# A change to a kernel

A Trainium2 kernel in raw Bass. Each change is traced through the code before it is run; then its result is given, and at the end why.

## The inputs

From the reference program:

~~~python
kernel_name = 'mk_adj_resnorm_d4_adj_r2_c228e2'
~~~

The reference program's inputs, by name, type and shape:

~~~text
x: float32 [4096, 64]
adj: int32 [4096, 4096]
L0_gnn_entity_embs: float32 [4096, 64]
L0_gnn_W: float32 [64, 64]
L0_gnn_a: float32 [128, 1]
L1_gnn_W: float32 [64, 64]
L1_gnn_a: float32 [128, 1]
L2_gnn_a: float32 [128, 1]
L3_gnn_a: float32 [128, 1]
~~~

## The kernel

This version passes the check below. Parts that the changes do not touch are left out, as marked.

~~~python
import math
from contextlib import ExitStack
import concourse.bass as bass
from concourse import mybir
ALU = mybir.AluOpType
ACT = mybir.ActivationFunctionType
AX = mybir.AxisListType
F32 = mybir.dt.float32
BF16 = mybir.dt.bfloat16
U8 = mybir.dt.uint8
I32 = mybir.dt.int32
U16 = mybir.dt.uint16
F8 = mybir.dt.float8e4
RMAX = bass.bass_isa.ReduceOp.max
P = 128
SLOPE = (0.2, 0.2, 0.01, 0.2)
# ... lines 17 to 22 left out
KS = 64
LEVEL = 6.75
RANGE = KS * STEP
MAX_SQUARES = 1e8
GUARD = 33.0
# ... lines 28 to 38 stand in the diff
NONE_AT = (7, 7, 5)
BOTH_AT = (7, 7, 6)
NATURAL_AT = 1
ROWS_AT = (24, 25, 26, 27)
# ... lines 43 to 48 left out
def build(nc, x, adj, ent, W0, a0, W1, a1, a2, a3, out):
    N, F = x.shape
    NB = N // P
    SB = 4
    NS = NB // SB
    CW = SB * P
    F1 = F + 1
    RING = 4
    URING = 8
# ... lines 58 to 61 left out
    TR = 4
# ... lines 63 to 65 left out
    NT = NB // SB
    ctx = ExitStack()
    with ctx:
# ... lines 69 to 77 left out
        identf = sb("identf", [P, P], F32)
        negb = sb("negb", [P, P], BF16)
        onesf = sb("onesf", [P, P], F32)
# ... lines 81 to 89 left out
        scol = sb("scol", [P, NB], F32)
        dcol = sb("dcol", [P, NB], F32)
        ycol = sb("ycol", [P, NB], F32)
# ... lines 93 to 95 left out
        drow = sb("drow", [P, N], F32)
        nat = sb("nat", [P, 2, SB, N], BF16)
        ring = sb("ring", [P, 4 * SB * CW], F32)
        rmax = sb("rmax", [P, SB, NCH], F32)
        sm = sb("sm", [P, 8, SB], F32)
        diag = sb("diag", [P, 4, SB, P], F32)
        stg = sb("stg", [P, 2, NB, CW], U8)
        numF = sb("numF", [P, 2 * CW], F32)
        bins = sb("bins", [P, CW], BF16)
        both = sb("both", [KS, CW], BF16)
        fold = sb("fold", [P, F], F32)
        foldb = sb("foldb", [P, F], BF16)
        onesb = sb("onesb", [KS, P], BF16)
# ... lines 109 to 113 left out
        warep = sb("warep", [F, P], F32)
        steps = sb("steps", [P, KS], F32)
        empty = sb("empty", [KS, NS], F32)
        lev = sb("lev", [P, 8], F32)
# ... lines 118 to 124 left out
        rcol = sb("rcol", [P, NB], F32)
        exps = ring[:, :].rearrange("p (r k i) -> p r k i", r=4, k=SB)
        U = ring[:, 0:4096].rearrange("p (r i) -> p r i", r=URING)
# ... lines 128 to 133 left out
        numT = numF[0:F1, 0:CW]
        ent_t = ring[:, 4096:6144].rearrange("p (b f) -> p b f", f=F)
        x_t = ring[:, 6144:8192].rearrange("p (b f) -> p b f", f=F)
        xT = [diag[0:F, c].rearrange("p k j -> p (k j)") for c in range(SB)]
        VW = [nat[:, 1, k].bitcast(F32).rearrange("p (b f) -> p b f", f=F) for k in range(2)]
        MT = sb("MT", [F, 2 * F], F32)
        EF = sb("EF", [P, 2, F1], F32)
        T = nat[:, 0].rearrange("p k j -> p (k j)").bitcast(F32).rearrange("p (t i) -> p t i", t=TR)
        VD = nat[:, 1, 2, 0:2048].bitcast(F32).rearrange("p (b f) -> p b f", f=32)
        IND = nat[:, 1, 2, 2048:4096].rearrange("p (b k) -> p b k", k=KS)
        N16 = [nat[:, 0, k].rearrange("p (q j) -> p q j", j=NB) for k in range(SB)]
        N8 = [nat[:, 0, k].bitcast(U8).rearrange("p (q j) -> p q j", j=2 * NB)[:, :, 0:NB] for k in range(SB)]
        NW = [nat[:, 0, k].bitcast(F32).rearrange("p (q t) -> p t q", t=2 * NT) for k in range(SB)]
        M = [stg[:, m].rearrange("p b i -> p (b i)") for m in range(2)]
        MW = [M[m].bitcast(U16).rearrange("p (t i) -> p t i", t=NT) for m in range(2)]
        MB = [M[m].rearrange("p (t i k) -> p t i k", t=NT, k=SB) for m in range(2)]
        M8 = [M[m].bitcast(F8).rearrange("p (t i k) -> p t i k", t=NT, k=SB) for m in range(2)]
# ... lines 151 to 154 left out
        accp = [ps("accp0"), ps("accp1")]
# ... lines 156 to 159 left out
        x_loaded = sem("x_loaded")
# ... lines 161 to 164 left out
        adj_v = adj.rearrange("(p b) j -> b p j", b=NB)
        nat_j = nat[:, :, :, :].rearrange("p h k (j b) -> p h k b j", b=NB)
        drow_b = drow[:, :].rearrange("p (j b) -> p b j", b=NB)
# ... lines 168 to 171 left out
        mask_t = maskT.rearrange("p (t i) -> p t i", t=NT)
        path = {n: sem(n) for n in (
            "diag_d", "drow_mm", "drow_ok", "cs_mm", "cs_ok", "mr_mm", "mr_ok",
            "binned", "diag_ok", "rows_mm", "rows_ev", "rows_ok", "turned", "saved", "stored0", "stored1",
            "w_full", "u_full", "p_full", "acc_full", "numt_ok", "nat_mm", "agg_ok")}
        L = [path | {n: sem(f"{n}_{l}") for n in (
            "ext_ready", "ext_all", "elu_in", "elu_out", "left", "go") + tuple(
# ... lines 179 to 185 stand in the diff
            "choice", "recips", "summed", "scaled", "activated", "squared", "normed",
            "d_ready", "q_ready", "w_ready", "vw_ready", "s_ready", "r_ready", "diags", "row_mm", "row_ok",
            "tiles", "used", "num_ok", "turned_mm", "turned_ok", "half_out") + tuple(
                f"mask{i}" for i in range(MR))}
# ... lines 190 to 209 left out
        def _(sp):
# ... lines 211 to 214 left out
            sp.dma_start(x_t, x_v).then_inc(x_loaded, 16)
            def general(l):
                S = L[l]
                for half in range(2):
                    sp.sem_inc(S[f"stored{half}"], 16)
                with sp.Fori(0, N - 2 * CW + 1, 2 * CW) as i0:
                    for half in range(2):
                        sp.wait_ge(S["saved"], i0 + (half + 1) * CW)
                        sp.dma_start(mask_v[:, :, bass.ds(i0 + half * CW, CW)], stg[:, half]).then_inc(
                            S[f"stored{half}"], 16)
                for half in range(2):
                    sp.wait_ge(S[f"stored{half}"], 16 + 16 * NS // 2)
# ... lines 227 to 231 left out
            def mask_load(n):
                g, t = n // NT, n % NT
                at = HALF * SB * (g % 2)
                sp.dma_start(mring[n % MR], mask_t[:, t, at:at + HALF * SB]).then_inc(C[f"mask{n % MR}"], 16)
            def fast():
                sp.wait_ge(Z["stored1"], 16 * NS // 2)
                sp.wait_ge(Z["y_full"], NB * NS)
                for n in range(2, STEPS * NT):
# ... lines 240 to 242 left out
            def others():
                for u in range(2):
                    sp.wait_ge(C[f"mask{u}"], 16)
                sp.wait_ge(Z["stored1"], 16 * NS // 2)
# ... lines 247 to 254 left out
            for s in range(NS):
                sp.wait_ge(Z["evacuated"], 2 * SB * (s + 1))
                sp.dma_start(mask_t[:, :, CW * SB * s:CW * SB * (s + 1)],
                             M[s % 2].rearrange("p (t i) -> p t i", t=NT)).then_inc(Z[f"stored{s % 2}"], 16)
            sp.wait_ge(Z["stored0"], 16 * NS // 2)
            sp.wait_ge(Z["stored1"], 16 * (NS // 2 - 1))
            sp.wait_ge(Z["y_full"], NB * (NS - 1))
            sp.wait_ge(Z["counted"], NS - 1)
# ... lines 263 to 265 left out
            for half in range(2):
                sp.wait_ge(C["half_out"], half + 1)
                b = slice(HB * half, HB * half + HB)
# ... lines 269 to 271 left out
        def _(pool):
            def adj_load(s, k):
                pool.dma_start(nat[:, 0, k, :], adj_v[s * SB + k]).then_inc(Z[f"adj{k}"], 16)
            nc.gpsimd.memset(VD[:, :, :], 0.0).then_inc(Z["zeroed"], 1)
# ... lines 276 to 285 stand in the diff
                    for k in range(SB):
                        pool.dma_start(nat[:, half, k, :], adj_v[s * SB + k]).then_inc(
                            S[f"landed{half * SB + k}"], 16)
                load(0, 0)
                load(1, 1)
                with pool.Fori(1, NS // 2) as J:
                    pool.wait_ge(S["turned"], J * 2 * NB - NB)
                    load(J * 2, 0)
                    pool.wait_ge(S["turned"], J * 2 * NB)
# ... lines 295 to 299 left out
            def others():
                for l in range(LAYERS):
                    extremes(l)
                    general(l)
                    pool.drain().then_inc(L[l]["left"], 1)
                    if l + 1 < LAYERS:
                        pool.wait_ge(L[l]["go"], 1)
# ... lines 307 to 319 stand in the diff
        def _(pe):
            pe.wait_ge(setup_dve, 1)
            pe.wait_ge(loaded0, 32)
            nc.tensor.matmul(Wp[3][0:F, 0:F], wmat[:, 0, :], identf[0:F, 0:F], start=True,
# ... lines 324 to 328 left out
            def colsums(l):
                S = L[l]
                V = h[src(l)]
                e = E[:, 1 if l == 1 else 0, :]
                for b in range(NB):
                    mm = nc.tensor.matmul(accp[0][0:F1, 0:P], V[:, b, :], onesf[:, :], start=(b == 0), stop=(b == NB - 1))
                mm.then_inc(S["cs_mm"], 1)
                pe.wait_ge(S["cs_ok"], 1)
                nc.tensor.matmul(accp[0][:, 0:F1], colsum[:, :], e, start=True, stop=True).then_inc(S["mr_mm"], 1)
            def row_product(m):
                pe.wait_ge(C["diags"], m + 1)
                if m >= 2:
                    pe.wait_ge(C["row_ok"], m - 1)
                nc.tensor.matmul(rowp[m % 2][:, :], onesf[:, :], diag[:, m % SB], start=True,
                                 stop=True).then_inc(C["row_mm"], 1)
            def tile(g, b):
# ... lines 345 to 349 left out
                for c in range(SB):
                    a = F * (c % 2)
                    mm = nc.tensor.matmul(Wp[2 * (g % 2) + c // 2][a:a + F, :], values[:, b, :],
                                          T[:, n % TR, CW * c:CW * c + CW], start=(b == 0), stop=(b == NB - 1))
                mm.then_inc(C["used"], 1)
            def natural(g):
                e = 1 if 1 + g // 2 == 1 else 0
                pe.wait_ge(C["num_ok"], 2 * g + 2)
                for c in range(SB):
# ... lines 359 to 361 left out
                    a = F * (c % 2)
                    for k in range(SB):
                        at = CW * (c // 2) + P * k
                        mm = nc.tensor.matmul(accp[c % 2][:, F1 * k:F1 * k + F1],
# ... lines 366 to 372 stand in the diff
                            pe.wait_ge(Z["agg_ok"], NS - 1 + g)
                        tile(g, b)
                        if g == 0 and b == 1:
                            natural0(NS - 1)
                        if g and b == NATURAL_AT:
                            natural(g - 1)
                        if g + 2 < STEPS + 1 and b in ROWS_AT:
                            row_product(SB * (g + 1) + ROWS_AT.index(b))
# ... lines 381 to 389 left out
            def general(l):
                S = L[l]
                V = h[src(l)]
                e = E[:, 1 if l == 1 else 0, :]
                for c in range(N // CW):
# ... lines 395 to 397 left out
                    nc.tensor.matmul(rowp[c % 2][:, :], onesf[:, :], diag[:, c % SB], start=True, stop=True).then_inc(
                        S["drow_mm"], 1)
                colsums(l)
                def row_products(s):
                    pe.wait_ge(S["diag_ok"], s + 1)
                    for q in range(2):
                        nc.tensor.matmul(rowp[q][:, :], onesf[:, :], diag[:, q], start=True, stop=True).then_inc(
                            S["rows_mm"], 1)
                def turn(s, half, t, first=False):
                    if t == 0:
                        pe.wait_ge(S["binned"], s * SB + SB)
                    if not (first and t < RING):
                        pe.wait_ge(S["u_full"], s * NB + t - RING + 1)
                    for k in range(SB):
                        mm = nc.tensor.matmul(Wp[t % RING][:, P * k:P * k + P], nat_j[:, half, k, t, :],
                                              negb[:, :], start=(k == 0), stop=True, skip_group_check=True)
                    mm.then_inc(S["turned"], 1)
                def add_rows(s, half, t):
                    if t == 0:
                        pe.wait_ge(S["rows_ok"], s + 1)
                    pe.wait_ge(S["saved"], (s * NB + t + 1) * (CW // NB))
                    nc.tensor.matmul(Wp[t % RING][:, :], picks[:, :], s2rows[:, half, :], start=False,
                                     stop=True, skip_group_check=True).then_inc(S["w_full"], 1)
                def sum_values(s, half, b):
                    pe.wait_ge(S["p_full"], s * NB + b + 1)
                    mm = nc.tensor.matmul(accp[half][0:F1, :], V[:, b, :], U[:, b % URING, :], start=(b == 0),
                                          stop=(b == NB - 1))
                    if b == NB - 1:
                        mm.then_inc(S["acc_full"], 1)
                def natural(s, bank):
                    pe.wait_ge(S["numt_ok"], s + 1)
                    for k in range(SB):
                        mm = nc.tensor.matmul(bank[:, F1 * k:F1 * k + F1], numT[:, P * k:P * k + P], e,
                                              start=True, stop=True)
                    mm.then_inc(S["nat_mm"], 1)
# ... lines 433 to 464 left out
                with pe.Fori(0, NS // 2 - 1) as J:
                    super_block(J * 2 + 1, 1)
                    super_block(J * 2 + 2, 0)
                super_block(NS - 1, 1, last=True)
                natural(NS - 1, accp[0])
# ... lines 470 to 487 stand in the diff
                    pe.wait_ge(loaded, 16 * 4)
                    nc.tensor.matmul(Wp[3][0:F, 0:F], wmat[:, 1, :], identf[0:F, 0:F], start=True,
                                     stop=True).then_inc(setup_pe, 1)
                    return
                pe.wait_ge(setup_dve, 3)
                for l in range(LAYERS):
                    for t in range(2):
                        n = 2 * l + t
                        nc.tensor.matmul(Wp[2][:, F * n:F * n + F], arep[:, n, :],
                                         wt[:, l, :] if l < 2 else identf[0:F, 0:F], start=True, stop=True)
                for m in range(2):
                    mm = nc.tensor.matmul(Wp[3][:, F * m:F * m + F], MT[:, :],
                                          wmat[:, 1, :] if m else identf[0:F, 0:F], start=True, stop=True)
                mm.then_inc(setup_pe, 1)
            def turn0(s, k):
                pe.wait_ge(Z["binned"], SB * s + k + 1)
                for m in range(2):
                    n = 2 * (SB * s + k) + m
                    if n >= 2:
                        pe.wait_ge(Z["evacuated"], n - 1)
                    for t in range(SB):
                        mm = nc.tensor.transpose(rowp[m][:, P * t:P * t + P], NW[k][:, SB * m + t, :], identf[:, :])
                    mm.then_inc(Z["turned"], 1)
            def count(s):
# ... lines 512 to 534 stand in the diff
                if t == 0 and s == 0:
                    pe.wait_ge(Z["values_ready"], 1)
                if t == 0 and s == 1:
                    pe.wait_ge(setup_dve, 4)
                if t == 0 and s >= 2:
                    pe.wait_ge(Z["agg_ok"], s - 1)
                pe.wait_ge(Z["e_full"], SB * (n + 1))
                num, den = Wp[2 * (s % 2)], Wp[2 * (s % 2) + 1]
                for k in range(SB):
                    a = F * (k % 2)
                    nc.tensor.matmul(num[a:a + F, :], VW[0][:, SB * t + k, :], exps[:, n % 4, k, :],
                                     start=(t == 0 and k < 2), stop=(t == NT - 1 and k >= 2))
                for k in range(SB):
                    mm = nc.tensor.matmul(den[32 * k:32 * k + 32, :], VD[:, SB * t + k, :], exps[:, n % 4, k, :],
                                          start=(t == 0), stop=(t == NT - 1))
                mm.then_inc(Z["t_used"], 1)
            def natural0(s):
                pe.wait_ge(Z["num_ok"], 2 * s + 2)
                bank = Wp[2 * (s % 2)]
                for k in range(SB):
                    nc.tensor.matmul(bank[:, F1 * k:F1 * k + F], numF[:, P * k:P * k + P], fold[:, :],
                                     start=True, stop=True)
                    mm = nc.tensor.matmul(bank[:, F1 * k + F:F1 * k + F1], numF[:, CW + P * k:CW + P * k + P],
                                          pick4[:, :], start=True, stop=True)
                mm.then_inc(Z["nat_mm"], 1)
# ... lines 560 to 570 stand in the diff
                levels(0)
                turns = {NT * s + k + TURN_FROM[min(s, 2)]: (s + 1, k) for s in range(NS - 1) for k in range(SB)}
                for s in range(NS):
                    more, at = s + 1 < NS, COUNT_AT[min(s, 2)]
                    for t in range(NT):
                        if NT * s + t in turns:
                            turn0(*turns[NT * s + t])
# ... lines 578 to 581 left out
                            natural0(s - 1)
                        if more and t == at:
                            count(s + 1)
                        if more and t == at + 1:
# ... lines 586 to 593 stand in the diff
        @block.scalar
        def _(act):
            for l, a in ((1, a1), (2, a2), (3, a3)):
                act.dma_start(acol[:, l, :], a.rearrange("(t f) o -> f (t o)", t=2),
                              allow_slow_non_contiguous=True).then_inc(loaded, 16)
            act.dma_start(wmat[:, 1, :], W1).then_inc(loaded, 16)
            def colsums(l):
                S = L[l]
                act.wait_ge(S["cs_mm"], 1)
                nc.scalar.activation(colsum[:, :], accp[0][0:F1, 0:P], ACT.Copy).then_inc(S["cs_ok"], 1)
                act.wait_ge(S["mr_mm"], 1)
                nc.scalar.activation(meanrow[:, :], accp[0][:, 0:F1], ACT.Copy).then_inc(S["mr_ok"], 1)
            def blocks(half, one):
                for b in range(HB * half, HB * half + HB):
                    one(slice(b, b + 1))
            def negative_exp(f):
                l, half = parts(f)
                B = slice(HB * half, HB * half + HB)
                act.wait_ge(C["recips"], f + 1)
                nc.scalar.activation(tmp[:, B, 0:F], tmp[:, B, 0:F], ACT.Exp)
                act.drain().then_inc(C["activated"], 1)
            def close(f):
                l, half = parts(f)
                B = slice(HB * half, HB * half + HB)
# ... lines 618 to 624 stand in the diff
                    for c in range(SB):
                        act.wait_ge(C["turned_mm"], SB * g + c + 1)
                        s0 = SB * (SB * half + c)
                        nc.scalar.activation(agg[:, s0:s0 + SB, :], accp[c % 2][:, 0:SB * F1].rearrange(
                            "p (k f) -> p k f", k=SB), ACT.Copy).then_inc(C["turned_ok"], 1)
# ... lines 630 to 633 left out
                else:
                    act.wait_ge(C["recips"], f + 1)
                    if OUTPUT[l] == ELU:
                        blocks(half, lambda b: nc.scalar.activation(Z[:, b, 0:F], A[:, b, 0:F], ACT.Relu,
                                                                    scale=fst[:, 1, b]))
                        act.drain()
                        nc.scalar.activation(Z[:, B, 0:F], Z[:, B, 0:F], ACT.Exp, scale=-1.0)
                    func = ACT.Copy if OUTPUT[l] == NONE else ACT.Relu
                    blocks(half, lambda b: nc.scalar.activation(A[:, b, 0:F], A[:, b, 0:F], func,
                                                                scale=fst[:, 0, b]))
                    act.drain().then_inc(C["activated"], 1)
                act.wait_ge(C["summed"], f + 1)
                blocks(half, lambda b: nc.scalar.activation(Z[:, b, 0:F], A[:, b, 0:F], ACT.Square,
                                                            bias=fst[:, 3, b], accum_out=fst[:, 4, b]))
                act.drain()
                nc.scalar.activation(fst[:, 6, B], fst[:, 4, B], ACT.Ln, scale=1.0 / F, bias=eps[:, 0:1])
                act.drain()
                nc.scalar.activation(fst[:, 7, B], fst[:, 6, B], ACT.Exp, scale=-0.5)
                act.drain().then_inc(C["squared"], 1)
                act.wait_ge(C["scaled"], f)
                blocks(half, lambda b: nc.scalar.activation(h[dst(l)][:, b, 0:F], A[:, b, 0:F], ACT.Identity,
                                                            scale=fst[:, 7, b], bias=fst[:, 8, b]))
# ... lines 656 to 660 left out
            def column_weights(f):
                l, half = parts(f)
                B = slice(HB * half, HB * half + HB)
                slope = SLOPE[l + 1]
                act.wait_ge(C["d_ready"], f + 1)
                nc.scalar.activation(qcol[:, (l + 1) % 2, B], dless[:, B], ACT.Exp, scale=1.0 - slope).then_inc(
                    C["q_ready"], 1)
                nc.scalar.activation(wcol[:, B], dless[:, B], ACT.Exp, scale=slope)
                act.drain().then_inc(C["w_ready"], 1)
            def row_weights(f):
                l, half = parts(f)
                Z = tmp
                B = slice(HB * half, HB * half + HB)
                act.wait_ge(C["s_ready"], f + 1)
                if f:
                    blocks(half, lambda b: nc.scalar.activation(Z[:, b, 0:F], Z[:, b, 0:F], ACT.Copy,
                                                                accum_out=scol[:, b]))
                    act.drain()
                    nc.scalar.activation(scol[:, B], scol[:, B], ACT.Relu, bias=bound[:, 0, l:l + 1])
                    act.drain()
                nc.scalar.activation(rcol[:, B], scol[:, B], ACT.Exp, scale=SLOPE[l + 1] - 1.0)
# ... lines 682 to 685 left out
            def row(f, c):
                half, m = f % 2, SB * f + c
                act.wait_ge(C["row_mm"], m + 1)
                at = CW * (SB * half + c)
                nc.scalar.activation(drow[:, at:at + CW], rowp[m % 2][:, :], ACT.Copy).then_inc(C["row_ok"], 1)
            def prepare(f):
# ... lines 692 to 699 left out
                for c in range(SB):
                    for k in range(SB):
                        b = HB * half + SB * c + k
                        mm = nc.scalar.activation(diag[:, c, k, :], identf[:, :], ACT.Copy, scale=rcol[:, b:b + 1])
                    mm.then_inc(C["diags"], 1)
# ... lines 705 to 719 left out
            def exp_of_negative(l):
                S = L[l]
                if OUTPUT[l] == ELU:
                    act.wait_ge(S["elu_in"], 1)
                    nc.scalar.activation(tmp[:, :, 0:F], tmp[:, :, 0:F], ACT.Exp).then_inc(S["elu_out"], 1)
            def general(l):
                S = L[l]
                for c in range(N // CW):
                    act.wait_ge(S["drow_mm"], c + 1)
                    nc.scalar.activation(drow_b[:, SB * c:SB * c + SB, :],
                                         rowp[c % 2][:, :].rearrange("p (b j) -> p b j", b=SB), ACT.Copy).then_inc(
                        S["drow_ok"], 1)
                colsums(l)
                def save(s, half, use, t):
                    if t == 0:
                        act.wait_ge(S[f"stored{half}"], use * 16 + 16)
                    act.wait_ge(S["turned"], s * NB + t + 1)
                    nc.scalar.activation(stg[:, half, t, :], Wp[t % RING][:, :], ACT.Relu,
                                         bias=1.0).then_inc(S["saved"], CW // NB)
                def exponential(s, b):
                    act.wait_ge(S["u_full"], s * NB + b + 1)
                    nc.scalar.activation(U[:, b % URING, :], U[:, b % URING, :], ACT.Exp,
                                         bias=dcol[:, b:b + 1]).then_inc(S["p_full"], 1)
                def evacuate_rows(s, half):
                    act.wait_ge(S["rows_mm"], 2 * s + 1)
                    nc.scalar.activation(s2hi[:, half, :], rowp[0][0:65, :], ACT.Copy).then_inc(S["rows_ev"], 1)
                    nc.scalar.activation(s2rows[0:1, half, :], rowp[0][0:1, :], ACT.Copy).then_inc(S["rows_ev"], 1)
                    act.wait_ge(S["rows_mm"], 2 * s + 2)
                    nc.scalar.activation(xrow[:, half, :], rowp[1][:, :], ACT.Copy).then_inc(S["rows_ev"], 1)
                def sums(s, half):
                    act.wait_ge(S["acc_full"], s + 1)
                    nc.scalar.activation(numT[:, :], accp[half][0:F1, :], ACT.Copy).then_inc(S["numt_ok"], 1)
                def turned_sums(s, bank):
                    act.wait_ge(S["nat_mm"], s + 1)
                    nc.scalar.activation(agg[:, bass.ts(s, SB), :],
                                         bank[:, 0:SB * F1].rearrange("p (k f) -> p k f", k=SB),
                                         ACT.Copy).then_inc(S["agg_ok"], 1)
# ... lines 757 to 774 left out
                with act.Fori(0, NS // 2 - 1) as J:
                    super_block(J * 2 + 1, 1, J)
                    super_block(J * 2 + 2, 0, J + 1)
                super_block(NS - 1, 1, NS // 2 - 1, last=True)
                sums(NS - 1, 1)
# ... lines 780 to 799 stand in the diff
                    act.wait_ge(Z["y_full"], NB * (s - 1))
                for m in range(2):
                    act.wait_ge(Z["turned"], 2 * (SB * s + k) + m + 1)
                    nc.scalar.activation(MW[s % 2][:, SB * m:SB * m + SB, 2 * P * k:2 * P * k + 2 * P],
                                         rowp[m][:, :].bitcast(U16).rearrange("p (t i) -> p t i", t=SB),
# ... lines 805 to 811 stand in the diff
                                     accum_out=empty[:, s:s + 1]).then_inc(Z["bins"], 1)
            def sums_out(s):
                if s:
                    act.wait_ge(Z["nat_mm"], s)
                act.wait_ge(Z["t_used"], NT * (s + 1))
                for m in range(2):
                    nc.scalar.activation(numF[:, CW * m:CW * m + CW], Wp[2 * (s % 2) + m][:, :],
                                         ACT.Copy).then_inc(Z["num_ok"], 1)
            def natural_out(s):
                act.wait_ge(Z["nat_mm"], s + 1)
                nc.scalar.activation(agg[:, SB * s:SB * s + SB, :], Wp[2 * (s % 2)][:, 0:SB * F1].rearrange(
                    "p (k f) -> p k f", k=SB), ACT.Copy).then_inc(Z["agg_ok"], 1)
            def first():
                act.wait_ge(setup_pe, 3)
                nc.scalar.activation(warep[:, :], Wp[3][0:F, P:2 * P], ACT.Copy).then_inc(Z["warep_ok"], 1)
                act.wait_ge(entities_loaded, 16)
                nc.scalar.activation(ring[:, 0:NB * F].rearrange("p (b f) -> p b f", f=F), ent_t,
                                     ACT.Square, accum_out=ext[:, 3:4])
                act.drain().then_inc(Z["squares"], 1)
                for c in range(2):
                    x_out(c)
# ... lines 833 to 844 stand in the diff
                for s in range(NS):
                    more, m = s + 1 < NS, min(s, 2)
                    for t in range(NT):
                        powers(s, t)
                        if more and t - EMPTY_AFTER[m] in range(SB):
                            evacuate0(s + 1, t - EMPTY_AFTER[m])
# ... lines 851 to 853 left out
                            natural_out(s - 1)
                        if s == NEGATIVE_AT[0] and t == NEGATIVE_AT[1]:
                            negative_exp(0)
                        if more and t == NONE_AT[m]:
# ... lines 858 to 865 stand in the diff
            act.drain().then_inc(Z["left"], 1)
            branch(act, fast, others)
        @block.vector
        def _(dve):
# ... lines 870 to 884 left out
            def rows_of(col, n):
                return col.unsqueeze(2).to_broadcast([P, n, F])
            def dots(l, t):
                node, col = ((h[res(l)], scol), (h[src(l)], dcol))[t]
                v.tensor_tensor(tmp[:, :, 0:F], node[:, :, 0:F],
                                wrow[:, l, t, :].unsqueeze(1).to_broadcast([P, NB, F]), ALU.mult)
                dve.drain()
                v.tensor_reduce(col[:, :], tmp[:, :, 0:F], AX.X, ALU.add)
                dve.drain()
            def column_scores(l):
                dots(l, 1)
# ... lines 896 to 898 left out
                v.tensor_scalar(ycol[:, :], dcol[:, :], -(1.0 - SLOPE[l]), None, ALU.mult)
            def row_scores_of(l):
                dots(l, 0)
                dve.drain().then_inc(hready, 1)
            v.memset(onesf[:], 1.0)
# ... lines 904 to 906 left out
            v.tensor_tensor_scan(count_row[:, :], onesf[:, :], onesf[:, :], -1.0, ALU.mult, ALU.add)
# ... lines 908 to 910 left out
            v.tensor_scalar(identf[:], count_row[:, :], base[:, 0:1], lane[:, 0:1], ALU.subtract, ALU.is_equal)
            dve.drain().then_inc(setup_dve, 1)
            v.memset(eps[:], EPS)
            v.memset(onesb[:], LEVEL)
            v.memset(lev[:, 0:1], -200.0)
            v.tensor_scalar(steps[:, :], count_row[:, 0:KS], STEP, None, ALU.mult)
            dve.wait_ge(loaded0, 32)
            def replicate(n, to):
                v.tensor_tensor(arep[:, n:to, :], onesf[0:F, :].unsqueeze(1).to_broadcast([F, to - n, P]),
                                acol[:, :, :].rearrange("f l t -> f (l t)")[:, n:to].unsqueeze(2).to_broadcast(
# ... lines 921 to 925 left out
            v.tensor_tensor(fold[:, :], identf[:, 0:F], identf[:, F:P], ALU.add)
            v.tensor_reduce(pick4[:, :], identf[:, :].rearrange("p (q r) -> p q r", r=32)[:, :, 0], AX.X, ALU.add)
# ... lines 928 to 940 left out
            BETA = 1.0 - SLOPE[0]
# ... lines 942 to 1033 left out
            def deviations(f):
                l, half = parts(f)
                B = slice(HB * half, HB * half + HB)
# ... lines 1037 to 1043 left out
            def half_score(f, t, col):
                l, half = parts(f)
                B = slice(HB * half, HB * half + HB)
                v.tensor_tensor(tmp[:, B, 0:F], h[dst(l)][:, B, 0:F],
                                wrow[:, l + 1, t, :].unsqueeze(1).to_broadcast([P, HB, F]), ALU.mult)
# ... lines 1049 to 1051 left out
            def columns(f):
                l, half = parts(f)
                B = slice(HB * half, HB * half + HB)
# ... lines 1055 to 1059 left out
            def row_scores(f):
                l, half = parts(f)
                B = slice(HB * half, HB * half + HB)
                if f == 0:
                    half_score(f, 0, scol)
                    v.tensor_scalar(scol[:, B], scol[:, B], bound[:, 0, l:l + 1], 0.0, ALU.add, ALU.max)
                else:
                    v.tensor_tensor(tmp[:, B, 0:F], h[dst(l)][:, B, 0:F],
                                    wrow[:, l + 1, 0, :].unsqueeze(1).to_broadcast([P, HB, F]), ALU.mult)
                dve.drain().then_inc(C["s_ready"], 1)
            def center(f):
                l, half = parts(f)
                B = slice(HB * half, HB * half + HB)
# ... lines 1073 to 1081 left out
            def norm(f):
                l, half = parts(f)
                B = slice(HB * half, HB * half + HB)
# ... lines 1085 to 1087 left out
                dve.drain()
            STAGES = (invert, add_up, deviations, columns, row_scores)
            def tile(g, b):
                half, par = g % 2, (1 + g // 2) % 2
# ... lines 1092 to 1098 stand in the diff
                    op0=ALU.max, op1=ALU.mult).then_inc(C["tiles"], 1)
            def step(g):
                f = g + 1
                dve.wait_ge(C["row_ok"], SB * (g + 1))
# ... lines 1103 to 1118 left out
            def general(l):
                S = L[l]
                slope = SLOPE[l]
                for c in range(NB // SB):
                    if c >= SB:
                        dve.wait_ge(S["drow_mm"], c - SB + 1)
                    v.tensor_tensor(diag[:, c % SB], identf[:, :].unsqueeze(1).to_broadcast([P, SB, P]),
                                    dcol[:, SB * c:SB * c + SB].unsqueeze(2).to_broadcast([P, SB, P]),
# ... lines 1127 to 1131 left out
                dve.wait_ge(S["drow_ok"], N // CW)
                dve.wait_ge(S["drow_mm"], N // CW)
                def binarise(half, k, turn):
                    dve.wait_ge(S[f"landed{half * SB + k}"], turn)
                    v.tensor_scalar(nat[:, half, k, :], nat[:, half, k, :], 0.0, ext[:, 3:4], ALU.is_le, ALU.mult)
                    dve.drain().then_inc(S["binned"], 1)
                def row_max(half, k, c):
                    dve.drain()
                    v.tensor_tensor_reduce(junk[:, :], drow[:, CHUNK * c:CHUNK * c + CHUNK],
# ... lines 1141 to 1143 left out
                def row_terms(s):
# ... lines 1145 to 1149 left out
                    sc = scol[:, bass.ts(s, SB)]
# ... lines 1151 to 1159 left out
                    v.tensor_tensor(diag[:, 0:2].rearrange("p q k j -> p (q k) j"),
                                    identf[:, :].unsqueeze(1).to_broadcast([P, 2 * SB, P]),
# ... lines 1162 to 1251 left out
            def leave(l):
                S = L[l]
                dve.wait_ge(S["agg_ok"], NS)
                dve.wait_ge(S["mr_ok"], 1)
                dve.drain().then_inc(S["left"], 1)
            def others():
# ... lines 1258 to 1261 left out
                v.tensor_scalar(negb[:], identf[:], -1.0, None, ALU.mult)
                for m in range(2):
                    v.tensor_copy(E[:, m, :], identf[0:F1, 0:F1])
# ... lines 1265 to 1269 left out
                for l in range(LAYERS):
                    column_scores(l)
                    row_scores_of(l)
                    general(l)
                    leave(l)
                    output(l, slice(0, NB))
# ... lines 1276 to 1290 stand in the diff
                n = NT * s + t
                if t == 0:
                    dve.wait_ge(Z["evacuated"], 2 * SB * (s + 1))
                if n >= 4:
# ... lines 1295 to 1301 stand in the diff
                v.tensor_tensor(IND[:, :, :], qcol[:, 0, :].unsqueeze(2).to_broadcast([P, NB, KS]),
                                steps[:, :].unsqueeze(1).to_broadcast([P, NB, KS]), ALU.is_ge).then_inc(
                    Z["ind_ready"], 1)
            def values0():
                dve.wait_ge(Z["w_ready"], 1)
                dve.wait_ge(Z["zeroed"], 1)
                v.tensor_copy(VD[:, :, 0:1], wcol[:, :].unsqueeze(2))
                v.tensor_tensor(VW[0][:, :, :], ent_t, rows_of(wcol[:, :], NB), ALU.mult)
                dve.drain().then_inc(Z["values_ready"], 1)
            def choose():
                dve.wait_ge(Z["squares_all"], 1)
                v.tensor_scalar(lev[:, 7:8], exta[:, 3:4], MAX_BOUND / MAX_SQUARES, None, ALU.mult)
                dve.wait_ge(Z["bins"], 2 * NS)
                v.tensor_reduce(lev[0:1, 6:7], empty[0:1, :], AX.X, ALU.add)
                dve.drain()
                v.tensor_scalar(lev[:, 4:5], lev[:, 4:5], MAX_BOUND / RANGE, bound[:, 5, 0:1], ALU.mult, ALU.max)
                v.tensor_scalar(lev[0:1, 6:7], lev[0:1, 6:7], 1.0e6, None, ALU.mult)
                dve.drain()
                v.tensor_tensor(lev[:, 4:5], lev[:, 4:5], lev[:, 7:8], ALU.max)
                dve.drain()
                v.tensor_tensor(lev[0:1, 4:5], lev[0:1, 4:5], lev[0:1, 6:7], ALU.max)
                dve.drain()
                v.tensor_scalar(choice[0:1, :], lev[0:1, 4:5], MAX_BOUND, None, ALU.is_le)
                dve.drain().then_inc(C["choice"], 1)
            def next_rows():
                dve.wait_ge(C["r_ready"], 1)
                dve.wait_ge(C["w_ready"], 1)
                B0 = slice(0, HB)
                for c in range(SB):
                    v.tensor_tensor(diag[:, c], identf[:, :].unsqueeze(1).to_broadcast([P, SB, P]),
                                    rcol[:, SB * c:SB * c + SB].unsqueeze(2).to_broadcast([P, SB, P]),
                                    ALU.mult).then_inc(C["diags"], 1)
                v.tensor_tensor(VW[1][:, B0, 0:F - 1], h[0][:, B0, 0:F - 1],
                                wcol[:, B0].unsqueeze(2).to_broadcast([P, HB, F - 1]), ALU.mult)
# ... lines 1336 to 1360 stand in the diff
                            guard_rows(s + 1)
                        for at, stage in FIRST_AT:
                            if at == (s, t):
                                if stage < 6:
# ... lines 1365 to 1370 left out
_INS = ["x", "adj", "L0_gnn_entity_embs", "L0_gnn_W", "L0_gnn_a", "L1_gnn_W", "L1_gnn_a", "L2_gnn_a", "L3_gnn_a"]
# ... lines 1372 to 1387 left out
~~~

## The check

Each version is built for the chip and then run in the instruction-level simulator with its race detector on. The run must end, and the outputs must be finite and agree with the reference within bounds. A version can fail by a data race, a semaphore race, a deadlock, NaN or inf, wrong values, a read of memory that it has not written, or a refusal by the build. The simulator fills memory that was never written with NaN and refuses most reads of bytes that still belong to an earlier tile.

## Change 1, to the kernel above

~~~diff
--- before.py
+++ after.py
@@ -28,11 +28,16 @@
 TOP = 10.0
 W_TOP = 60.0
 LOW = 120.0
-MASK = 64.0
+MASK = 1.0
+SMALLEST = 2.0 ** -9
 DVE_AT = ((4, 6, 9, 12, 14), (5, 10, 14, 16, 18), (5, 9, 13, 16, 18), (5, 8, 12, 15, 18))
 FIRST_AT = (((4, 7), 0), ((5, 2), 1), ((5, 4), 2), ((5, 6), 3), ((6, 4), 4), ((6, 6), 5), ((7, 1), 7), ((7, 5), 6))
 NEGATIVE_AT = (5, 0)
-ROWS0_AT = (2, 3, 4, 5)
+S_ROW_AT = {(1, 1): 2, (1, 7): 3, (2, 5): 4, (3, 5): 5, (4, 5): 6, (5, 5): 7}
+S_ROW_OUT_AT = {(1, 4): 2, (2, 3): 3, (3, 1): 4, (4, 1): 5, (5, 1): 6, (6, 1): 7}
+S_DIAG_AT = {(1, 2): (2, 3), (2, 4): (4,), (3, 4): (5,), (4, 4): (6,), (5, 4): (7,)}
+ROWS0_AT = {1: (0, 1), 2: (2, 3)}
+ROWS0_OUT_AT = {4: (0,), 5: (1, 2), 6: (3,)}
 TURN_FROM = (2, 0, -2)
 EMPTY_AFTER = (3, 2, 0)
 COUNT_AT = (5, 3, 1)
@@ -179,7 +184,7 @@
                 f"landed{i}" for i in range(2 * SB))} for l in range(LAYERS)]
         Z = {n: sem("z_" + n) for n in (
             "ext_ready", "ext_all", "squares", "squares_all", "zeroed", "w_ready", "lev_ready", "cols_ready",
-            "values_ready", "ind_ready", "x_kept", "warep_ok", "xt_mm", "xt_ok", "row_mm", "row_ok", "binned", "turned", "evacuated", "counted",
+            "values_ready", "ind_ready", "x_kept", "diags", "warep_ok", "xt_mm", "xt_ok", "row_mm", "row_ok", "binned", "turned", "evacuated", "counted",
             "bins", "folded", "levels", "x_ok", "e_full", "t_used", "num_ok", "nat_mm", "agg_ok",
             "y_full", "stored0", "stored1", "adj0", "adj1", "adj2", "adj3", "left", "go", "x_again")}
         C = {n: sem(n) for n in (
@@ -276,10 +281,14 @@
             pool.wait_ge(loaded0, 32)
             adj_load(0, 0)
             pool.wait_ge(entities_loaded, 16)
-            adj_load(0, 1)
-            pool.wait_ge(x_loaded, 16)
-            for k in range(2, SB):
+            for k in range(1, SB):
                 adj_load(0, k)
+            def binarise0(s, k):
+                pool.wait_ge(Z[f"adj{k}"], 16 * (s + 1))
+                nc.gpsimd.tensor_scalar(N8[k], N16[k], MASK, 0.0, ALU.min, ALU.max).then_inc(Z["binned"], 1)
+            def next_load(s, k):
+                pool.wait_ge(Z["turned"], 2 * (SB * s + k + 1))
+                adj_load(s + 1, k)
             def general(l):
                 S = L[l]
                 def load(s, half):
@@ -307,13 +316,20 @@
                         pool.drain()
             pool.wait_ge(Z["ext_ready"], 1)
             nc.gpsimd.partition_all_reduce(exta[:, 0:2], ext[:, 0:2], P, RMAX).then_inc(Z["ext_all"], 1)
+            pool.wait_ge(x_loaded, 16)
             nc.gpsimd.tensor_copy(h[0][:, :, 0:F], x_t).then_inc(Z["x_kept"], 1)
             pool.wait_ge(Z["squares"], 1)
             nc.gpsimd.partition_all_reduce(exta[:, 3:4], ext[:, 3:4], P, RMAX).then_inc(Z["squares_all"], 1)
-            for s in range(NS - 1):
-                for k in range(SB):
-                    pool.wait_ge(Z["turned"], 2 * (SB * s + k + 1))
-                    adj_load(s + 1, k)
+            for k in range(SB):
+                next_load(0, k)
+            for s in range(1, NS):
+                binarise0(s, 0)
+                for k in range(1, SB):
+                    binarise0(s, k)
+                    if s + 1 < NS:
+                        next_load(s, k - 1)
+                if s + 1 < NS:
+                    next_load(s, SB - 1)
             pool.drain().then_inc(Z["left"], 1)
             branch(pool, lambda: None, others)
         @block.tensor
@@ -366,7 +382,6 @@
                                               numF[a:a + F, at:at + P], EF[a:a + F, e, :], start=True, stop=True)
                     mm.then_inc(C["turned_mm"], 1)
             def fast():
-                pe.sem_inc(C["used"], TR)
                 for g in range(STEPS):
                     for b in range(NB):
                         if b == 0 and g < 2:
@@ -470,18 +485,20 @@
             def turn_x(c):
                 if c == 0:
                     pe.wait_ge(x_loaded, 16)
-                if c >= 2:
-                    pe.wait_ge(Z["xt_ok"], c - 1)
                 for k in range(SB):
                     mm = nc.tensor.transpose(Wp[c % 2][0:F, P * k:P * k + P], x_t[:, SB * c + k, :], identf[:, :])
                 mm.then_inc(Z["xt_mm"], 1)
             def s_row(c):
-                if c == 0:
-                    pe.wait_ge(Z["warep_ok"], 1)
-                pe.wait_ge(Z["xt_ok"], c + 1)
-                if c >= 2:
-                    pe.wait_ge(Z["row_ok"], c - 1)
-                nc.tensor.matmul(accp[c % 2][:, :], warep[:, :], xT[c % SB], start=True, stop=True).then_inc(
+                if c < 2:
+                    if c == 0:
+                        pe.wait_ge(Z["warep_ok"], 1)
+                    pe.wait_ge(Z["xt_ok"], c + 1)
+                    nc.tensor.matmul(accp[c][:, :], warep[:, :], xT[c], start=True, stop=True).then_inc(
+                        Z["row_mm"], 1)
+                    return
+                pe.wait_ge(Z["diags"], c - 1)
+                pe.wait_ge(Z["x_ok"], c)
+                nc.tensor.matmul(accp[1][:, :], onesf[:, :], diag[:, c % SB], start=True, stop=True).then_inc(
                     Z["row_mm"], 1)
             def more_weights(part):
                 if part == 0:
@@ -512,23 +529,21 @@
                 pe.wait_ge(Z["evacuated"], 2 * SB * (s + 1))
                 if s == 0:
                     pe.wait_ge(Z["ind_ready"], 1)
-                    pe.wait_ge(Z["row_ok"], NT - 1)
                 else:
                     pe.wait_ge(Z["x_ok"], s)
+                pe.wait_ge(Z["row_ok"], max(s + 1, 2))
                 for b in range(NB):
                     a = KS * (b % 2)
-                    mm = nc.tensor.matmul(accp[0][a:a + KS, :], IND[:, b, :], M8[s % 2][:, b // SB, :, b % SB],
+                    mm = nc.tensor.matmul(accp[1][a:a + KS, :], IND[:, b, :], M8[s % 2][:, b // SB, :, b % SB],
                                           start=(b < 2), stop=(b >= NB - 2))
                 mm.then_inc(Z["counted"], 1)
             def fold_bins(s):
                 pe.wait_ge(Z["bins"], 2 * s + 1)
-                if s == 0:
-                    pe.wait_ge(Z["row_ok"], NT)
                 nc.tensor.matmul(accp[1][0:KS, :], foldb[:, :], bins[:, :], start=True, stop=True).then_inc(
                     Z["folded"], 1)
             def levels(s):
                 pe.wait_ge(Z["bins"], 2 * s + 2)
-                nc.tensor.matmul(accp[0][:, :], onesb[:, :], both[:, :], start=True, stop=True).then_inc(
+                nc.tensor.matmul(accp[1][:, :], onesb[:, :], both[:, :], start=True, stop=True).then_inc(
                     Z["levels"], 1)
             def sums0(s, t):
                 n = NT * s + t
@@ -560,11 +575,9 @@
             def first():
                 for c in range(2):
                     turn_x(c)
+                for c in range(2):
+                    s_row(c)
                 for k in range(SB):
-                    for c in (2 * k, 2 * k + 1):
-                        s_row(c)
-                        if c + 2 < NT:
-                            turn_x(c + 2)
                     turn0(0, k)
                 count(0)
                 fold_bins(0)
@@ -586,8 +599,11 @@
                             fold_bins(s + 1)
                         if more and t == at + 2:
                             levels(s + 1)
-                        if s == NS - 1 and t in ROWS0_AT:
-                            row_product(ROWS0_AT.index(t))
+                        if (s, t) in S_ROW_AT:
+                            s_row(S_ROW_AT[s, t])
+                        if s == NS - 1:
+                            for m in ROWS0_AT.get(t, ()):
+                                row_product(m)
             first()
             pe.drain().then_inc(Z["left"], 1)
             branch(pe, fast, others)
@@ -618,7 +634,7 @@
                 A, Z = agg, tmp
                 if l:
                     g = f - 2
-                    act.wait_ge(C["used"], TR + NB * (g + 1))
+                    act.wait_ge(C["used"], NB * (g + 1))
                     for b in range(2):
                         nc.scalar.activation(numF[:, CW * b:CW * b + CW], Wp[2 * half + b][:, :],
                                              ACT.Copy).then_inc(C["num_ok"], 1)
@@ -780,20 +796,22 @@
                 turned_sums(NS - 1, accp[0])
             def x_out(c):
                 act.wait_ge(Z["xt_mm"], c + 1)
-                if c >= SB:
-                    act.wait_ge(Z["row_mm"], c - SB + 1)
                 nc.scalar.activation(xT[c % SB], Wp[c % 2][0:F, :], ACT.Copy).then_inc(Z["xt_ok"], 1)
             def s_row(c):
                 act.wait_ge(Z["row_mm"], c + 1)
-                nc.scalar.activation(drow[:, CW * c:CW * c + CW], accp[c % 2][:, :], ACT.Identity,
-                                     scale=1.0 - SLOPE[0], bias=lev[:, 1:2]).then_inc(Z["row_ok"], 1)
+                cs = slice(CW * c, CW * c + CW)
+                if c < 2:
+                    nc.scalar.activation(drow[:, cs], accp[c][:, :], ACT.Identity, scale=1.0 - SLOPE[0],
+                                         bias=lev[:, 1:2]).then_inc(Z["row_ok"], 1)
+                else:
+                    nc.scalar.activation(drow[:, cs], accp[1][:, :], ACT.Copy).then_inc(Z["row_ok"], 1)
             def powers(s, t):
                 n = NT * s + t
                 for k in range(SB):
                     b = SB * t + k
                     act.wait_ge(Z["y_full"], SB * n + k + 1)
                     e = nc.scalar.activation(exps[:, n % 4, k, :], exps[:, n % 4, k, :], ACT.Exp,
-                                             scale=1.0 / MASK, bias=ycol[:, b:b + 1]).then_inc(Z["e_full"], 1)
+                                             bias=ycol[:, b:b + 1]).then_inc(Z["e_full"], 1)
             def evacuate0(s, k):
                 if k == 0 and s >= 2:
                     act.wait_ge(Z[f"stored{s % 2}"], 16 * (s // 2))
@@ -805,7 +823,7 @@
                                          ACT.Copy).then_inc(Z["evacuated"], 1)
             def none_above(s):
                 act.wait_ge(Z["counted"], s + 1)
-                nc.scalar.activation(bins[:, :], accp[0][:, :], ACT.Exp, scale=-1.0).then_inc(Z["bins"], 1)
+                nc.scalar.activation(bins[:, :], accp[1][:, :], ACT.Exp, scale=-64.0 / SMALLEST).then_inc(Z["bins"], 1)
             def none_in_both(s):
                 act.wait_ge(Z["folded"], s + 1)
                 nc.scalar.activation(both[:, :], accp[1][0:KS, :], ACT.Exp, scale=100.0, bias=lev[0:KS, 0:1],
@@ -833,12 +851,10 @@
                 act.wait_ge(Z["lev_ready"], 1)
                 nc.scalar.activation(wcol[:, :], dcol[:, :], ACT.Exp, scale=SLOPE[0],
                                      bias=lev[:, 3:4]).then_inc(Z["w_ready"], 1)
-                for c in range(NT):
+                for c in range(2):
                     s_row(c)
-                    if c + 2 < NT:
-                        x_out(c + 2)
-                    if c % 2:
-                        evacuate0(0, c // 2)
+                for k in range(SB):
+                    evacuate0(0, k)
                 none_above(0)
                 none_in_both(0)
                 act.wait_ge(Z["cols_ready"], 1)
@@ -858,8 +874,11 @@
                             none_above(s + 1)
                         if more and t == BOTH_AT[m]:
                             none_in_both(s + 1)
-                        if s == NS - 1 and t >= SB:
-                            row(0, t - SB)
+                        if (s, t) in S_ROW_OUT_AT:
+                            s_row(S_ROW_OUT_AT[s, t])
+                        if s == NS - 1:
+                            for c in ROWS0_OUT_AT.get(t, ()):
+                                row(0, c)
                     if s == NS - 2:
                         weights(0)
             first()
@@ -1092,7 +1111,8 @@
                 n = g * NB + b
                 if b % SB == 0:
                     dve.wait_ge(C[f"mask{n // SB % MR}"], 16 * (n // (SB * MR) + 1))
-                dve.wait_ge(C["used"], n + 1)
+                if n >= TR:
+                    dve.wait_ge(C["used"], n - TR + 1)
                 v.scalar_tensor_tensor(
                     out=T[:, n % TR, :], in0=drow[:, HALF * half:HALF * half + HALF],
                     scalar=qcol[:, par, b:b + 1], in1=mtile[n // SB % MR][:, :, b % SB],
@@ -1276,15 +1296,24 @@
                     if l + 1 < LAYERS:
                         dve.wait_ge(L[l]["go"], 1)
                         dve.drain()
-            def binarise0(s, k):
-                dve.wait_ge(Z[f"adj{k}"], 16 * (s + 1))
+            def binarise0(k):
+                dve.wait_ge(Z[f"adj{k}"], 16)
                 v.tensor_scalar(N8[k], N16[k], 0.0, MASK, ALU.is_gt, ALU.mult).then_inc(Z["binned"], 1)
+            def s_scores():
+                dots(0, 0)
+                v.tensor_scalar(rcol[:, :], scol[:, :], BETA, lev[:, 1:2], ALU.mult, ALU.add)
+                dve.drain()
+            def s_diag(c):
+                v.tensor_tensor(diag[:, c % SB], identf[:, :].unsqueeze(1).to_broadcast([P, SB, P]),
+                                rcol[:, SB * c:SB * c + SB].unsqueeze(2).to_broadcast([P, SB, P]),
+                                ALU.mult).then_inc(Z["diags"], 1)
             def guard_rows(s):
                 dve.wait_ge(Z["levels"], s + 1)
-                if s == 0:
-                    dve.wait_ge(Z["row_ok"], NT)
+                if s:
+                    dve.wait_ge(Z["y_full"], NB * s)
+                dve.wait_ge(Z["row_ok"], max(s + 1, 2))
                 cs = slice(CW * s, CW * s + CW)
-                v.scalar_tensor_tensor(out=drow[:, cs], in0=accp[0][:, :], scalar=lev[:, 5:6],
+                v.scalar_tensor_tensor(out=accp[0][:, :], in0=accp[1][:, :], scalar=lev[:, 5:6],
                                        in1=drow[:, cs], op0=ALU.add, op1=ALU.min)
                 dve.drain().then_inc(Z["x_ok"], 1)
             def weights0(s, t):
@@ -1295,7 +1324,7 @@
                     dve.wait_ge(Z["t_used"], n - 3)
                 for k in range(SB):
                     b = SB * t + k
-                    v.scalar_tensor_tensor(out=exps[:, n % 4, k, :], in0=drow[:, CW * s:CW * s + CW],
+                    v.scalar_tensor_tensor(out=exps[:, n % 4, k, :], in0=accp[0][:, :],
                                            scalar=ccol[:, b:b + 1], in1=MB[s % 2][:, t, :, k], op0=ALU.max,
                                            op1=ALU.mult).then_inc(Z["y_full"], 1)
             def thresholds():
@@ -1336,25 +1365,22 @@
                 v.tensor_copy(VW[1][:, B0, F - 1:F], wcol[:, B0].unsqueeze(2))
                 dve.drain().then_inc(C["vw_ready"], 1)
             def first():
-                binarise0(0, 0)
                 constants()
                 thresholds()
-                binarise0(0, 1)
+                binarise0(0)
                 values0()
-                binarise0(0, 2)
-                binarise0(0, 3)
+                for k in range(1, SB):
+                    binarise0(k)
                 guard_rows(0)
                 dve.wait_ge(Z["x_kept"], 1)
                 dve.wait_ge(Z["squares"], 1)
                 for s in range(NS):
                     for t in range(NT):
                         weights0(s, t)
-                        if s == 0 and t in range(1, SB + 1):
-                            binarise0(1, t - 1)
-                        if s and s + 1 < NS and t < 2:
-                            binarise0(s + 1, t + 2)
-                        if s + 2 < NS and t >= NT - 2:
-                            binarise0(s + 2, t - NT + 2)
+                        if (s, t) == (1, 1):
+                            s_scores()
+                        for c in S_DIAG_AT.get((s, t), ()):
+                            s_diag(c)
                         if s == 0 and t in (5, 7):
                             more_weights((t - 5) // 2)
                         if s + 1 < NS and t == NT - 1:
~~~

### Trace

1. Hunks in order.
   - Constants: MASK 64 to 1, SMALLEST, and schedule tables for score rows and diagonals.
   - New semaphore z_diags.
   - Pool: adj loads ungated; `binarise0` for s>=1; x_loaded wait moved.
   - PE: `sem_inc(C["used"], TR)` removed.
   - PE: `turn_x`/`s_row` cut to c<2, with diagonal rows into accp[1]; count, fold and levels all in accp[1]; ROWS0_AT pairs.
   - ACT: `used` threshold, x_out, s_row, Exp scales, none_above bank, row schedule.
   - DVE: `used` wait, binarise0 for s=0 only, s_scores, s_diag; guard_rows writes accp[0], which weights0 reads.

2. Sizes. ent_t holds 2048 = NB*F floats per partition; F1*SB and the `F:P` fold give F=64, so NB=32, NS=NT=8.

3. Does byte 1 survive the mask path? The transpose moves fp32 words of four bytes; mixed words such as 0x00404040 were already subnormal, so 0x00010101 adds no new class. ACT copies u16 0x0101 = 257, exact. As fp8e4, byte 1 is 2^-9, which matches SMALLEST, so `scale=-64.0 / SMALLEST` gives exp(-64*count). Both halves empty folds to 2, and 100*2-200 = 0; one empty gives about exp(-100). weights0 multiplies by 1 and Exp loses 1/MASK together. In the fast layers the factor scales numerator and denominator alike. This closes on the arithmetic.

4. Is Pool's binarisation equal? `N16[k], MASK, 0.0, ALU.min, ALU.max` maps 0 to 0 and 1 to 1. It differs from is_gt only for fractional adj, and the generator is not printed; an adjacency of 0/1 is assumed. Both operands are SBUF, legal for GpSimd. Each element lands at or below its source byte in the same partition.

5. Can different increments meet a `binned` wait? DVE gives 1..4. Pool's first comes after next_load(0,3), which waits turned>=8, so PE has passed binned>=4. They are ordered. Pool reloads slot k at turned>=2(4s+k+1), after PE read it. For s=1 the loads follow turned 10, 12, 14, 16, while PE turns (1,k) at steps 2..5. For s=7 no load follows. No cycle.

6. accp[0] ownership. PE s_row(0) writes it, ACT reads it (row_ok 1), and guard_rows(0) waits `max(s + 1, 2)` = 2 before writing. guard_rows(1) waits y_full 32, guard_rows(7) waits 224: earlier reads are done. The drain precedes weights0. One PSUM input, fp32 PSUM output: allowed by the Trainium skill's PSUM page. Fast `natural` writes accp[0] after DVE's last reads, through y_full, e_full and PE's sums.

7. accp[1] ownership. ACT reads row 1, then count(0) waits row_ok 2. bins 1 precedes fold, bins 2 precedes levels, and guard_rows reads before x_ok 1. count(1) waits x_ok 1. s_row(2) waits x_ok 2; count(2) waits row_ok 3. s_row(3) waits x_ok 3; count(3) waits row_ok 4. s_row(7) waits x_ok 7; count(7) waits row_ok 8. Every handover in the bank has a wait.

8. Do these waits deadlock?
   - s_row(2) at PE (1,1) needs diags 1, after weights0(1,2), n=10, t_used 7: already reached.
   - count(2) at (1,3) needs ACT (1,4), thus DVE n=12, t_used 9: met by sums through (1,0). Its evacuated 24 needs ACT (1,5), n=13, t_used 10: met.
   - fold(2) at (1,4) needs ACT (1,7), n=15, t_used 12: sums through (1,3) suffice.
   - s_row(3) at (1,7) needs guard_rows(2), whose levels came at (1,5).
   - count(3) at (2,1) needs ACT (2,3), n=19, t_used 16: sums through (1,7).
   - s_row(4) at (2,5) needs DVE to end s=2, n=23, t_used 20: sums through (2,3).
   - The pattern repeats to s_row(7) at (5,5), out at (6,1), beside count(7).

   The placement of sums0 is in a left-out line; these margins hold when it runs each t before the later items.

9. Diagonals. s_diag(2..7) use slots 2,3,0,1,2,3. s_diag(6) at (4,4) follows guard_rows(4), row_ok 5, so s_row(2)'s read is finished; s_diag(7) follows row_ok 6. next_rows rewrites all four in s=7 after guard_rows(7), row_ok 8. xT slots 0 and 1 are freed by row_ok 2. Ones times the diagonal gives rcol[j,4c+k] at column 128k+j, the layout turn_x produces.

10. Are s_scores' operands written? x is in h[0], and DVE waited x_kept. wrow for l=0 comes from PE's n=0..7 products; DVE's more_weights(1) runs at (0,7), before (1,1). Its body is left out, but the others path reads wrow of layer 0 likewise. That h[res(0)] is h[0] agrees with the pool copy; `res` itself is left out. rcol's next visible writer is ACT after s_ready, at (6,6), later than s_diag at (5,4).

11. Ring overwrite. weights0(0,3) overwrites x_t. PE's turn_x reads precede row_ok 2 through xt_mm, xt_ok and row_mm; Pool's read precedes x_kept. Ordered.

12. Last rows. PE (7,2) runs row_product(2) and (3), needing C row_ok 1 and 2 from ACT (7,4) and (7,5). DVE n=61 needs t_used 58, i.e. the sum of (7,1), done. rowp's earlier ACT reads reach PE through DVE's evacuated 64 and the diags increment.

13. `used` without the preload. DVE waits n-3 instead of n+1 less 4, and ACT waits NB*(g+1): equal shifts. T slots for n<4 overlay nat[:,0]; PE's last turn there precedes evacuated 64, which DVE waited at (7,0). No printed consumer keeps the old offset.

14. Weighing. No printed line yields a fault. The riskiest new access is DVE's rewrite of accp[0] with the shared accp[1] chain; it is closed by `dve.wait_ge(Z["y_full"], NB * s)`, `dve.wait_ge(Z["row_ok"], max(s + 1, 2))` and PE's `pe.wait_ge(Z["x_ok"], c)`. What remains is doubt over the unprinted adj values, `res` and wrow lines. The forecast is a pass.

Verdict before the run: it passes the check (chance of passing: 80 in 100).

### Result

The version passed the check. It also gave the right result on a Trainium2 chip.

## Why change 1 passed

A near version failed with a data race:

~~~text
RaceCondition: Single-core race (core 0)
WRITE(accp0) without proper synchronization with prior op READ(accp0) which is DVE instruction #168, but this WRITE is only synchronized with DVE instructions through #164.
Prior Instruction I-14534 : DVE TensorScalarPtr out=[dt.float32@ring_set+7680:[[8192, 128], [1, 512]]] in=[dt.float32@accp0_set:[[512, 128], [1, 512]], dt.float32@ccol_set+31:[[32, 128], [1, 1]], dt.uint8@stg_set+14339:[[32768, 128], [4, 512]]] op0=AluOpType.max reverse0=False op1=AluOpType.mult reverse1=False apply_transpose=False is_tensor_scalar_addr=False is_scalar_tensor_tensor=True is_tensor_tensor_scan=False negate_second_output=False  update:S[z_y_full]++1
[cut]
~~~

From that version to this one:

~~~diff
--- before.py
+++ after.py
@@ -1310,4 +1310,6 @@
             def guard_rows(s):
                 dve.wait_ge(Z["levels"], s + 1)
+                if s:
+                    dve.wait_ge(Z["y_full"], NB * s)
                 dve.wait_ge(Z["row_ok"], max(s + 1, 2))
                 cs = slice(CW * s, CW * s + CW)
~~~

`weights0` reads its row from `accp[0]`, and `guard_rows(s)` rewrites that bank for the next super-block. Both are DVE instructions, and the waits on PE's `levels` and ACT's `row_ok` before the rewrite do not cover the last reads.

The near version had no `y_full` wait there. Its message names a DVE read of `accp0` as instruction #168, while the write is ordered only through #164. The operands fix the reader: `ccol_set+31` is b=31, `ring_set+7680` is slot 3, k=3 (3·2048+3·512), and `stg_set+14339` is t=7, k=3 in half 0 (7·2048+3). That is the last `weights0` instruction of an even s. The writer is not printed; likely it is `guard_rows(s + 1)`.

The added `dve.wait_ge(Z["y_full"], NB * s)` closes it. Each of the 32 reads of a super-block increments `y_full`, so `guard_rows(1)` waits for 32 and `guard_rows(7)` for 224.

The rule comes from the message: DVE program order alone does not order this write after the read. The Trainium skill's Vector engine page warns about a same-engine read-after-write. The near version on a chip: not run.

Bank `accp[1]` is handed over between super-blocks by `row_ok` and `x_ok`, and within one by `counted`, `bins`, `folded` and `levels`.

The trace in hindsight. The forecast was right. Step 6 decided it: it takes `accp[0]` from ACT's read through `guard_rows(0)` and closes the rewrites with y_full 32 and 224, which is the wait the near version lacks. Steps 7 and 8 hold on recount, for example n=15 needs t_used 12 and n=19 needs 16.

A false phrase, in step 1: "adj loads ungated". Only the `x_loaded` wait before slots 2 and 3 was dropped; `pool.wait_ge(loaded0, 32)` and `pool.wait_ge(entities_loaded, 16)` still stand before the loads. It did not affect the outcome.

Steps 4, 8 and 10 rested on unprinted adj values, the left-out `sums0` placement, and the `res` and weight lines. The pass settles them for the tested inputs; fractional adj values: not run.

To carry over. When a reused PSUM bank becomes both the output of one DVE instruction and the input of later ones, check that the next overwrite stands behind a wait that covers every earlier DVE read, or behind an explicit drain, since the race detector does not accept DVE program order for it.
